# A change to a kernel

A Trainium2 kernel in raw Bass. Each change is traced through the code before it is run; then its result is given, and at the end why.

## The inputs

From the reference program:

~~~python
kernel_name = 'mk_metaformer_d4_conv_nhwc768_r4_90e6b5'
~~~

The reference program's inputs, by name, type and shape:

~~~text
x: float32 [1, 16, 16, 192]
L0_conv_wq: float32 [12, 16, 192]
L0_conv_bq: float32 [12, 16]
L0_conv_wk: float32 [12, 16, 192]
L0_conv_bk: float32 [12, 16]
L0_conv_wv: float32 [12, 16, 192]
L0_conv_bv: float32 [12, 16]
L0_conv_rel_pos_h: float32 [31, 16]
L0_conv_rel_pos_w: float32 [31, 16]
L0_conv_proj_w: float32 [192, 192]
L0_conv_proj_b: float32 [192]
L0_ffn_Wg: float32 [192, 8]
L0_ffn_W1: float32 [8, 192, 768]
L0_ffn_b1: float32 [8, 768]
L0_ffn_W2: float32 [8, 768, 192]
L0_ffn_b2: float32 [8, 192]
L1_conv_qkv_w: float32 [192, 576]
L1_conv_qkv_b: float32 [576]
L1_conv_proj_w: float32 [192, 192]
L1_conv_proj_b: float32 [192]
L1_conv_rel_pos_h: float32 [63, 16]
L1_conv_rel_pos_w: float32 [63, 16]
L1_ffn_Wr: float32 [192, 8]
L1_ffn_br: float32 [8]
L1_ffn_Wfc: float32 [8, 192, 768]
L1_ffn_bfc: float32 [8, 768]
L1_ffn_Wproj: float32 [8, 768, 192]
L1_ffn_bproj: float32 [8, 192]
L2_conv_qkv_w: float32 [192, 576]
L2_conv_qkv_b: float32 [576]
L2_conv_proj_w: float32 [192, 192]
L2_conv_proj_b: float32 [192]
L2_conv_rel_pos_h: float32 [63, 16]
L2_conv_rel_pos_w: float32 [63, 16]
L2_ffn_ln1_w: float32 [192]
L2_ffn_ln2_w: float32 [192]
L2_ffn_c_attn_w: float32 [576, 192]
L2_ffn_c_proj_w: float32 [192, 192]
L2_ffn_w_g: float32 [8, 192]
L2_ffn_c_fc: float32 [8, 192, 768]
L2_ffn_c_proj_e: float32 [8, 768, 192]
L3_conv_gate_w: float32 [8, 192]
L3_conv_w1: float32 [8, 768, 192]
L3_conv_b1: float32 [8, 768]
L3_conv_w2: float32 [8, 192, 768]
L3_conv_b2: float32 [8, 192]
L3_conv_ws1: float32 [768, 192]
L3_conv_bs1: float32 [768]
L3_conv_ws2: float32 [192, 768]
L3_conv_bs2: float32 [192]
L3_ffn_Wg_s: float32 [1, 192, 384]
L3_ffn_Wu_s: float32 [1, 192, 384]
L3_ffn_Wd_s: float32 [1, 384, 192]
L3_ffn_Wg_r: float32 [8, 192, 384]
L3_ffn_Wu_r: float32 [8, 192, 384]
L3_ffn_Wd_r: float32 [8, 384, 192]
L3_ffn_W_router: float32 [192, 8]
L3_ffn_expert_bias: float32 [8]
~~~

## The kernel

This version passes the check below. Parts that the changes do not touch are left out, as marked.

~~~python
from contextlib import ExitStack
import concourse.bass as bass
from concourse import mybir
F32 = mybir.dt.float32
F32R = mybir.dt.float32r
U32 = mybir.dt.uint32
ALU = mybir.AluOpType
ACT = mybir.ActivationFunctionType
AX = mybir.AxisListType
P = 128
SIDE = 16
T = SIDE * SIDE
TT = T // P
C = 192
KC = 2
CH = C // KC
CR = C - P
NH = 12
HD = C // NH
SLOT = 64
PAIRS = NH // 2
GROUPS = NH // 4
REL = 2 * SIDE - 1
RELS = 2 * REL
RELW = RELS * NH
RELH = RELW // KC
E = 8
HB = 3
CAP = 64
NEG = -3.0e38
CONST = {}
_at = 0
for _name, _n in (("ident", P), ("earlier", P), ("ones", P), ("iota", E), ("onehot", TT * 2 * SIDE), ("rowhot", TT * SIDE), ("places", 64),
                  ("causal", P)):
    CONST[_name] = slice(_at, _at + _n)
    _at += _n
CONST_W = _at
ATTN = (dict(rel=True, eps=1e-6), dict(rel=True, eps=1e-6), dict(rel=True, eps=1e-6), dict(rel=False, eps=1e-5))
MOE = (
# ... lines 40 to 45 left out
BASE = [sum(m["n"] for m in MOE[:i] if not m["cap"]) for i in range(len(MOE) + 1)]
EP = E // 2
SHIFT = (0, 0, 0, 0, 1)
USED = ((0, 0), (4, 4), (8, 8), (9, 9), (14, 13))
FUNC = {"relu": ACT.Relu, "gelu_tanh": ACT.Gelu_apprx_tanh, "gelu": ACT.Gelu, "glu": ACT.Silu}
BLOCKS = (("attn", 0), ("moe", 0), ("attn", 1), ("moe", 1), ("attn", 2), ("attn", 3), ("moe", 2), ("moe", 3), ("moe", 4))
LN_WEIGHT = {("attn", 3): 0, ("moe", 2): 1}
def metaformer_kernel(nc, a, out):
    ctx = ExitStack()
    with ctx:
        def sb(name, shape, dt=F32):
            return ctx.enter_context(nc.sbuf_tensor(name, shape, dt))
        def sem(name):
            return ctx.enter_context(nc.semaphore(name))
# ... lines 60 to 68 left out
        xT = sb("xT", [P, KC, T])
        consts = sb("consts", [P, CONST_W])
        ident = consts[:, CONST["ident"]]
        wqkv = sb("wqkv", [CH, 4, KC, 3 * C])
        wproj = sb("wproj", [P, 4, GROUPS, C])
        bqkv = sb("bqkv", [P, 3, 3 * C])
        bproj = sb("bproj", [P, 3, C])
# ... lines 76 to 79 left out
        relall = sb("relall", [P, TT, RELS, NH])
        rel = sb("rel", [P, TT, 2, SIDE, NH])
        q_st = sb("q_st", [P, TT, NH, SLOT])
        k_st = sb("k_st", [P, TT, NH, SLOT])
# ... lines 84 to 96 left out
        w2 = [sb(f"w2_{s}", [P, 2 * HB * C]) for s in range(4)]
        w1 += [wqkv[:, :, :, :].rearrange("p i c n -> p (i c n)")[:, k * KC * 768:(k + 1) * KC * 768] for k in range(2)]
        w2 += [wproj[:, :, :, :].rearrange("p i g n -> p (i g n)")[:, 0:2 * HB * C],
               bqkv[:, :, :].rearrange("p i n -> p (i n)")[:, 0:2 * HB * C]]
        w1 += [kT[:, :, :, :].rearrange("p a h t -> p (a h t)")[:, k * KC * 768:(k + 1) * KC * 768] for k in range(2)]
        w2 += [qT[:, :, :].rearrange("p a t -> p (a t)")[:, 0:2 * HB * C],
               relall[:, :, :, :].rearrange("p t r n -> p (t r n)")[:, 0:2 * HB * C]]
        wr = sb("wr", [P, 5, KC, E])
        rbias = sb("rbias", [P, 2, TT, E])
        b1 = sb("b1", [P, 3, 9 * 2 * HB])
        b2 = sb("b2", [9, 3, C])
        lnw = sb("lnw", [CH, 2, KC])
        w1_hi, w1_lo = sb("w1_hi", [P, KC, 768], F32R), sb("w1_lo", [P, KC, 768], F32R)
        xT_hi, xT_lo = sb("xT_hi", [P, KC, T], F32R), sb("xT_lo", [P, T], F32R)
        hid = sb("hid", [P, 2 * HB, T])
        silu_g = sb("silu_g", [P, HB, T])
        logits = sb("logits", [P, TT, E])
        top8 = sb("top8", [P, TT, 8])
        top_i = sb("top_i", [P, TT, 8], U32)
        top_f = sb("top_f", [P, TT, 2])
        nmax_l = sb("nmax_l", [P, TT])
        expl = sb("expl", [P, TT, E])
        first = sb("first", [P, TT, E])
        sel = sb("sel", [P, TT, E])
        chosen = sb("chosen", [P, TT, E])
        den = sb("den", [P, TT])
        rden = sb("rden", [P, TT])
        place = sb("place", [P, TT, E])
        gates = sb("gates", [P, TT, E + 1])
        gT = sb("gT", [E + 1, T])
        disp = probs[:, 0].rearrange("p t h k -> p t (h k)")
        comb = probs[:, 1].rearrange("p t h k -> p t (h k)")
        combT = pT[:, 0].rearrange("p t h k -> p (t h) k")
        xdT = pT[0:CH, 1].rearrange("p t h k -> p t (h k)")
        hplaceT = hid[:, 0:HB, :].rearrange("p c t -> p (c t)")
        scratch = nc.dram_tensor("rel_scratch", [3, T, RELW], F32, kind="Internal").ap()
        bank = [ctx.enter_context(nc.psum_tensor(f"bank{i}", [P, 512], F32)) for i in range(8)]
        B_QT0, B_QK, B_REL, B_V = 0, (1, 2), (3, 4, 5, 6), 7
        B_KT, B_QT = (0, 1, 2), (3, 4, 5)
        B_S, B_PT, B_O, B_PROJ = ((6, 7), (0, 1)), (2, 3), (4, 5, 4), (6, 7)
        B_H, B_Y, B_R, B_B2 = (0, 1, 2), (3, 4), 5, 6
        B_LN, B_WARM = (7, 6), 0
        B_XD, B_HP, B_HT, B_YP, B_SUM = (0, 1), ((0, 1), (2, 3)), (5, 6), 7, 4
        x_in, c_in = sem("x_in"), sem("consts_in")
        aw_in = [sem(f"attn_weights_in{i}") for i in range(4)]
        mw_in = [sem(f"moe_small_in{i}") for i in range(5)]
        w1_in = [sem(f"expert_w1_in{s}") for s in range(8)]
        w2_in = [sem(f"expert_w2_in{s}") for s in range(8)]
        rel_out = [sem(f"rel_to_dram{t}") for t in range(TT)]
        rel_in = [sem(f"rel_from_dram{t}") for t in range(TT)]
        y_out = sem("result_out")
        dve_own, pool_own = sem("dve_own"), sem("pool_own")
        pool_ready, warm_ready = sem("pool_constants_ready"), sem("warm_up_operand_ready")
        kst_ready = sem("k_onehots_ready")
        var_ready, rstd_ready, xn_ready = sem("var_ready"), sem("rstd_ready"), sem("xn_ready")
        xT_psum, xT_act, xT_dve = sem("xT_psum"), sem("xT_act"), sem("xT_dve")
        qTs_psum, qTs_ready = sem("qTs_psum"), sem("qTs_ready")
        qk_psum, k_ready = sem("qk_psum"), sem("k_ready")
        rel_psum, rel_dve, rel_act = sem("rel_psum"), sem("rel_copied_dve"), sem("rel_copied_act")
        q_ready, q_rel_ready, q_clear = sem("q_ready"), sem("q_rel_ready"), sem("q_rel_cleared")
        kw_psum, kw_act, kw_dve = sem("keys_w_psum"), sem("keys_w_act"), sem("keys_w_dve")
        v_psum, v_ready = sem("v_psum"), sem("v_ready")
        kT_psum, kT_dve, kT_act = sem("kT_psum"), sem("kT_dve"), sem("kT_act")
        qT_psum, qT_dve, qT_act = sem("qT_psum"), sem("qT_dve"), sem("qT_act")
        s_psum, nmax_ready, exp_ready = sem("scores_psum"), sem("nmax_ready"), sem("exp_ready")
        rinv_ready, p_ready, p_ready_dve = sem("rinv_ready"), sem("probs_ready"), sem("probs_ready_dve")
        pT_psum, pT_dve, pT_act = sem("pT_psum"), sem("pT_dve"), sem("pT_act")
        o_psum, o_ready = sem("o_psum"), sem("o_ready")
        proj_psum = sem("proj_psum")
        r_psum, negm_ready, expl_ready = sem("router_psum"), sem("neg_logit_max_ready"), sem("exp_logits_ready")
        sel_ready, pos_psum, gates_ready = sem("selection_ready"), sem("positions_psum"), sem("gates_ready")
        gT_psum, gT_ready, b2_psum = sem("gatesT_psum"), sem("gatesT_ready"), sem("b2_psum")
        h_psum, h_ready = sem("hidden_psum"), sem("hidden_ready")
        silu_ready, glu_ready = sem("silu_ready"), sem("glu_ready")
        xT_hi_ready, xT_lo_ready = sem("xT_high_ready"), sem("xT_low_ready")
        w1_hi_ready, w1_lo_ready = sem("w1_high_ready"), sem("w1_low_ready")
        disp_ready, comb_ready = sem("dispatch_ready"), sem("combine_ready")
        xd_psum, xd_act, xd_dve = sem("dispatched_psum"), sem("dispatched_act"), sem("dispatched_dve")
        combT_psum, combT_act, combT_dve = sem("combT_psum"), sem("combT_act"), sem("combT_dve")
        hp_psum, hp_ready = sem("pair_hidden_psum"), sem("pair_hidden_ready")
        hpT_psum, hpT_act, hpT_dve = sem("pair_hiddenT_psum"), sem("pair_hiddenT_act"), sem("pair_hiddenT_dve")
        yp_psum, yp_ready, sum_psum = sem("pair_out_psum"), sem("pair_out_ready"), sem("sum_psum")
        y_psum, acc_done = sem("expert_out_psum"), sem("expert_out_added")
        def w1_cols(w, b):
            w = w[:, :] if len(w.shape) == 2 else w[:, :, :].rearrange("p k n -> p (k n)")
            return w.rearrange("p (k n) -> p k n", k=KC)[:, :, b * 2 * P:(b + 1) * 2 * P]
        def ln_bank(t, rows):
            return bank[B_LN[t]][0:rows, 0:KC * P].rearrange("p (k n) -> p k n", k=KC)
        def keys_of(n, t):
            return (t + 1) * P if n == 3 else T
        def scores_bank(n, p, t):
            return bank[B_S[p % 2][t]][:, :].rearrange("p (h k) -> p h k", h=2)[:, :, 0:keys_of(n, t)]
        def split_count(m):
            return m + 1 if m < 2 else m
        def rel_ap(i, t, along):
            step_h, step_w = SIDE * RELW, RELW
            if along == 0:
                first_at, step_h = t * (SIDE // TT) * NH, step_h + NH
            else:
                first_at, step_w = REL * NH, step_w + NH
            return bass.AP(scratch.tensor, i * T * RELW + t * P * RELW + first_at,
                           [[step_h, SIDE // TT], [step_w, SIDE], [1, SIDE * NH]])
        def sides(n):
            return 1 if n == 0 else 2
        def rel_copies(n, t):
            return sum(TT * sides(i) for i in range(n)) + (t + 1) * sides(n)
        def kw_bank(i, row):
            return bank[B_REL[i]][row:row + SIDE, 0:3 * P].rearrange("p (a k) -> p a k", a=3)
        def kw_rows(i, head):
            row = head * SLOT + HD + SIDE
            return kT[row:row + SIDE, 3 * (i // 2):3 * (i // 2) + 3, head, (i % 2) * P:(i % 2 + 1) * P]
        block = ctx.enter_context(nc.Block())
        @block.sync
        def _(sp):
            def load_expert(m, j, i):
                e = 2 * j + i
                s = e if m == 2 else (i + SHIFT[m]) % 2
                first = isinstance(j, int) and j == 0
                last = 2 * j + BASE[m] + i - 1
                two_slots = s < 2 and not (first and m in (0, 3))
                if s in (4, 5):
                    sp.wait_ge(qk_psum, 3 * TT)
                elif s in (6, 7):
                    sp.wait_ge(s_psum, len(ATTN) * PAIRS * TT)
                elif m == 3 and first:
                    sp.wait_ge(yp_psum, 1)
                elif two_slots:
                    sp.wait_ge(w1_lo_ready, 3 * last)
                n2 = a[f"M{m}_w2"].shape[2]
                sp.dma_start(w1[s][0:a[f"M{m}_w1"].shape[1], :], a[f"M{m}_w1"][bass.ds(e, 1)].rearrange("a p n -> (a p) n"))\
                    .then_inc(w1_in[s], 16)
                if two_slots:
                    sp.wait_ge(y_psum, 2 * last)
                sp.dma_start(w2[s][:, 0:n2], a[f"M{m}_w2"][bass.ds(e, 1)].rearrange("a p n -> (a p) n"))\
                    .then_inc(w2_in[s], 16)
            def load_attn(i):
                sp.dma_start(wqkv[:, i], a[f"A{i}_wqkv"]).then_inc(aw_in[i], 16)
                sp.dma_start(wproj[:, i], a[f"A{i}_wproj"]).then_inc(aw_in[i], 16)
                if ATTN[i]["rel"]:
                    sp.dma_start(bq_col[:, i], a[f"A{i}_bq"]).then_inc(aw_in[i], 16)
                    sp.dma_start(reltab[:, i], a[f"A{i}_reltab"]).then_inc(aw_in[i], 16)
                    sp.dma_start(bqkv[:, i], a[f"A{i}_bqkv"].partition_broadcast(P)).then_inc(aw_in[i], 16)
                    sp.dma_start(bproj[:, i], a[f"A{i}_bproj"].partition_broadcast(P)).then_inc(aw_in[i], 16)
            def load_small(m):
                sp.dma_start(wr[0:a[f"M{m}_wr"].shape[0], m], a[f"M{m}_wr"]).then_inc(mw_in[m], 16)
                if MOE[m]["rbias"]:
                    for t in range(TT):
                        sp.dma_start(rbias[:, m // 4, t], a[f"M{m}_rbias"].partition_broadcast(P)).then_inc(mw_in[m], 16)
                if MOE[m]["b"]:
                    n = MOE[m]["n"]
                    k = (0, 1, None, 2)[m]
                    sp.dma_start(b1[:, k, 0:n * 2 * HB], a[f"M{m}_b1"]).then_inc(mw_in[m], 16)
                    sp.dma_start(b2[0:n, k], a[f"M{m}_b2"]).then_inc(mw_in[m], 16)
            sp.dma_start(x[:, :, :], a["x"].rearrange("(t p) c -> p t c", p=P)).then_inc(x_in, 16)
            sp.dma_start(consts[:, :], a["consts"]).then_inc(c_in, 16)
            load_attn(0)
            load_small(0)
            for kind, n in BLOCKS:
                if kind == "attn":
                    if n < 3:
                        if n == 2:
                            load_expert(2, 1, 0)
                            load_expert(2, 1, 1)
                        for i in range(2):
                            load_expert(n, 0, i)
                        if n < 2:
                            load_attn(n + 1)
                            load_small(n + 1)
                        else:
                            load_attn(3)
                            for m in (2, 3, 4):
                                load_small(m)
                            sp.dma_start(lnw[:, :, :], a["lnw"]).then_inc(mw_in[2], 16)
                    if ATTN[n]["rel"]:
                        for t in range(TT):
                            sp.wait_ge(rel_dve, TT * n + t + 1)
                            sp.wait_ge(rel_act, TT * n + t + 1)
                            offsets = sides(n) * REL
                            sp.dma_start(scratch[n, t * P:(t + 1) * P, 0:offsets * NH],
                                         relall[:, t, 0:offsets].rearrange("p r n -> p (r n)")).then_inc(rel_out[t], 16)
                        for t in range(TT):
                            sp.wait_ge(rel_out[t], 16 * (n + 1))
                            for along in range(sides(n)):
                                sp.dma_start(rel[:, t, along].rearrange("p r n -> p (r n)"), rel_ap(n, t, along))\
                                    .then_inc(rel_in[t], 16)
                    if n == 2:
                        for e in (4, 5):
                            load_expert(2, e // 2, e % 2)
                else:
                    if n > 2:
                        for i in range(2):
                            load_expert(n, 0, i)
                    if n == 2:
                        for e in (6, 7):
                            load_expert(n, e // 2, e % 2)
                        continue
                    with sp.Fori(1, E // 2) as j:
                        for i in range(2):
                            load_expert(n, j, i)
                    if MOE[n]["n"] > E:
                        load_expert(n, E // 2, 0)
            sp.wait_ge(acc_done, 2 * BASE[-1])
            sp.dma_start(out.rearrange("(t p) c -> p t c", p=P), x[:, :, :]).then_inc(y_out, 16)
            sp.wait_ge(y_out, 16)
        @block.gpsimd
        def _(pool):
            own = [0]
            def then(ins):
                own[0] += 1
                ins.then_inc(pool_own, 1)
            def ln(n):
                pool.wait_ge(var_ready, n + 1)
                pool.tensor_tensor(rstd[:, :], var_eps[:, :], minus_half[:, :], ALU.pow).then_inc(rstd_ready, 1)
            pool.memset(minus_half[:, :], -0.5).then_inc(pool_own, 1)
            pool.wait_ge(pool_own, 1)
            ln(0)
            pool.memset(q_st[:, :, :, :], 0.0).then_inc(pool_ready, 1)
            pool.memset(k_st[:, :, :, :], 0.0).then_inc(pool_ready, 1)
            pool.memset(v_st[:, :, :, :], 0.0).then_inc(pool_ready, 1)
            pool.memset(kT[:, :, :, :], 0.0).then_inc(pool_ready, 1)
            pool.memset(gates[:, :, E:E + 1], 1.0).then_inc(pool_ready, 1)
            pool.wait_ge(c_in, 16)
            pool.wait_ge(pool_ready, 2)
            for t in range(TT):
                at = CONST["onehot"].start + t * 2 * SIDE
                oh = consts[:, at:at + 2 * SIDE].unsqueeze(1).broadcast_to([P, NH, 2 * SIDE])
                pool.tensor_copy(k_st[:, t, :, HD:HD + 2 * SIDE], oh).then_inc(kst_ready, 1)
                at = CONST["rowhot"].start + t * SIDE
                oh = consts[:, at:at + SIDE].unsqueeze(1).broadcast_to([P, NH, SIDE])
                pool.tensor_copy(q_st[:, t, :, HD + SIDE:HD + 2 * SIDE], oh).then_inc(kst_ready, 1)
            def attn(n):
                if not ATTN[n]["rel"]:
                    pool.wait_ge(qT_psum, 3 * n)
                    pool.memset(q_st[:, :, :, HD:HD + 2 * SIDE], 0.0).then_inc(q_clear, 1)
                for p in range(PAIRS):
                    g = n * PAIRS + p
                    for t in range(1 if p == 0 else 0, TT):
                        pool.wait_ge(rinv_ready, TT * g + t + 1)
                        keys = keys_of(n, t)
                        pr = probs[:, p % 2, t, :, 0:keys]
                        pool.tensor_tensor(pr, pr, rinv[:, p % 2, t].unsqueeze(2).broadcast_to([P, 2, keys]), ALU.mult)\
                            .then_inc(p_ready, 1)
# ... lines 339 to 360 left out
        def _(act):
            def x_transposed(k, weight):
# ... lines 363 to 371 left out
                for c in range(KC if weight is not None else 0):
                    act.wait_ge(mw_in[2], 32)
                    ins = act.activation(xT[0:CH, c, 0:P], ln_bank(0, CH)[:, c], ACT.Copy, scale=lnw[:, weight, c:c + 1])
                if weight is None:
                    ins = act.activation(xT[0:rows, :, 0:P], ln_bank(0, rows), ACT.Copy)
                ins.then_inc(xT_act, 1)
            def attn(n):
                if ATTN[n]["rel"]:
                    for t in range(TT):
                        act.wait_ge(rel_psum, 4 * n + 2 * t + 2)
                        offsets = sides(n) * REL
                        act.activation(relall[:, t, 0:offsets, NH // 2:NH],
                                       bank[B_REL[2 * t + 1]][:, 0:offsets * NH // 2].rearrange("p (r n) -> p r n", n=NH // 2),
                                       ACT.Copy).then_inc(rel_act, 1)
                if n == 0:
                    act.wait_ge(pool_ready, 4)
                    for i in range(4):
                        act.wait_ge(kw_psum, i + 1)
                        act.activation(kw_rows(i, 0), kw_bank(i, HD + SIDE), ACT.Copy).then_inc(kw_act, 1)
                rows = HD + SIDE if n == 0 else SLOT
                for b in range(3):
                    act.wait_ge(kT_psum, 3 * n + b + 1)
                    act.activation(kT[0:rows, 2 * b:2 * b + 2, 0, :],
                                   bank[B_KT[b]][0:rows, :].rearrange("p (a t) -> p a t", a=2), ACT.Copy).then_inc(kT_act, 1)
                for b in (0, 2):
                    act.wait_ge(qT_psum, 3 * n + b + 1)
                    act.activation(qT[:, 2 * b:2 * b + 2, :].rearrange("p a t -> p (a t)"), bank[B_QT[b]][:, :], ACT.Copy).then_inc(qT_act, 1)
                def exps(p):
                    for t in range(TT):
                        act.wait_ge(nmax_ready, 2 * (n * PAIRS + p) + t + 1)
                        for h in range(2):
                            act.activation(probs[:, p % 2, t, h, 0:keys_of(n, t)], scores_bank(n, p, t)[:, h], ACT.Exp, bias=nmax[:, p % 2, t, h:h + 1],
                                           accum_out=rsum[:, p % 2, t, h:h + 1]).then_inc(exp_ready, 1)
                def outputs(g):
                    act.wait_ge(o_psum, n * PAIRS + 2 * (g + 1))
                    act.activation(oT[:, g, :], bank[B_O[g]][:, 0:T], ACT.Copy).then_inc(o_ready, 1)
                exps(0)
                exps(1)
                for p in range(PAIRS):
                    act.wait_ge(pT_psum, n * PAIRS + p + 1)
                    act.activation(pT[:, p % 2, 0].rearrange("p h t -> p (h t)"), bank[B_PT[0]][:, :], ACT.Copy).then_inc(pT_act, 1)
                    if p + 2 < PAIRS:
                        exps(p + 2)
                    if p and p % 2 == 0:
                        outputs(p // 2 - 1)
                outputs(GROUPS - 1)
            def split(m, j, i, b):
                s = (i + SHIFT[m]) % 2
                if b == 0:
                    act.wait_ge(w1_in[s], 16 * (j + USED[m][s] + 1))
                act.activation(w1_cols(w1_hi, b), w1_cols(w1[s], b), ACT.Copy).then_inc(w1_hi_ready, 1)
            def places():
                act.wait_ge(xd_psum, 1)
                act.activation(xdT[:, 0], bank[B_XD[0]][0:CH, :], ACT.Copy, scale=lnw[:, 1, 0:1]).then_inc(xd_act, 1)
                def gelu(ep):
                    for b in range(2):
                        act.wait_ge(hp_psum, 2 * ep + b + 1)
                        if ep and b:
                            act.wait_ge(hpT_psum, 2 * ep)
                        act.activation(hplace[:, b * 384:(b + 1) * 384], bank[B_HP[ep % 2][b]][:, 0:384], ACT.Gelu)\
                            .then_inc(hp_ready, 1)
# ... lines 433 to 440 left out
            def moe(m, k):
# ... lines 442 to 445 left out
                if cfg["b"]:
                    act.wait_ge(mw_in[m], {0: 48, 1: 80, 3: 48}[m])
                def expert(j, i, last=False):
                    g = BASE[m] + i
                    for b in range(HB):
                        act.wait_ge(h_psum, 3 * (2 * j + g) + b + 1)
                        if cfg["act"] == "glu":
                            act.activation(silu_g[:, b, :], bank[B_H[b]][:, 0:T], ACT.Silu).then_inc(silu_ready, 1)
                        elif not cfg["b"]:
                            act.activation(hid[:, 2 * b:2 * b + 2, :].rearrange("p c t -> p (c t)"), bank[B_H[b]][:, :],
                                           FUNC[cfg["act"]]).then_inc(h_ready, 1)
# ... lines 457 to 461 left out
                                                     FUNC[cfg["act"]], bias=b1[:, kb, bass.ds(at, 1)])
                            ins.then_inc(h_ready, 1)
                        if not last:
                            split(m, j + i, 1 - i, b)
                if cfg["cap"]:
                    return places()
                expert(0, 0)
                if cfg["b"]:
                    kb = (0, 1, None, 2)[m]
                    act.wait_ge(gT_psum, kb + 1)
                    act.activation(gT[0:cfg["n"], :], bank[B_R][0:cfg["n"], T:2 * T], ACT.Copy).then_inc(gT_ready, 1)
                expert(0, 1)
                with act.Fori(1, (cfg["n"] - 1) // 2) as j:
                    for i in range(2):
                        expert(j, i)
                if cfg["n"] > E:
                    expert(E // 2, 0, last=True)
                else:
                    expert(E // 2 - 1, 0)
                    expert(E // 2 - 1, 1, last=True)
            k = 0
            for kind, n in BLOCKS:
                if kind == "moe" and n != 2:
                    for b in range(HB):
                        split(n, 0, 0, b)
                x_transposed(k, LN_WEIGHT.get((kind, n)))
                if kind == "attn":
                    attn(n)
                else:
                    moe(n, k)
                k += 1
        @block.tensor
        def _(pe):
            def x_transposed(k, n):
                wide = P if BLOCKS[k][0] == "moe" and BLOCKS[k][1] != 2 else CH
                stay_warm(9 if BLOCKS[k] == ("attn", 3) else 5)
                if k == 0:
                    pe.wait_ge(c_in, 16)
                for t in range(TT):
                    pe.wait_ge(xn_ready, 2 * n + t + 1)
                    for c in range(KC):
                        ins = pe.transpose(bank[B_LN[t]][0:wide, c * P:(c + 1) * P], xn[:, t, c * wide:(c + 1) * wide], ident)
                    ins.then_inc(xT_psum, 1)
                stay_warm(2 if BLOCKS[k][0] == "moe" else 1)
            def stay_warm(times, b=B_WARM):
                for _ in range(times):
                    pe.matmul(bank[b][:, 0:T], warm[:, 0:P], warm[:, :], start=True, stop=True)
            def attn(n, k):
                pe.wait_ge(aw_in[n], 96 if ATTN[n]["rel"] else 32)
                pe.wait_ge(xT_act, k + 1)
                pe.wait_ge(xT_dve, k + 1)
                if ATTN[n]["rel"]:
                    for h in range(KC):
                        for c in range(KC):
                            ins = pe.matmul(bank[B_QT0][0:CH, h * T:(h + 1) * T], wqkv[:, n, c, h * CH:(h + 1) * CH],
                                            xT[0:CH, c, :], start=(c == 0), stop=(c == KC - 1))
                    ins.then_inc(qTs_psum, 1)
                def values():
                    for t in range(TT):
                        for c in range(KC):
                            ins = pe.matmul(bank[B_V][:, t * C:(t + 1) * C], xT[0:CH, c, t * P:(t + 1) * P],
                                            wqkv[:, n, c, 2 * C:3 * C], start=(c == 0), stop=(c == KC - 1))
                    ins.then_inc(v_psum, 1)
                if ATTN[n]["rel"]:
                    values()
                if ATTN[n]["rel"]:
                    pe.wait_ge(qTs_ready, 2 * (n + 1))
                    for t in range(TT):
                        for h in range(KC):
                            cols = sides(n) * REL * NH // 2
                            pe.matmul(bank[B_REL[2 * t + h]][:, 0:cols], qTs[:, h, t * P:(t + 1) * P], reltab[:, n, 0:cols],
                                      start=True, stop=True).then_inc(rel_psum, 1)
                for t in range(TT):
                    for c in range(KC):
                        ins = pe.matmul(bank[B_QK[t]][:, 0:2 * C], xT[0:CH, c, t * P:(t + 1) * P], wqkv[:, n, c, 0:2 * C],
                                        start=(c == 0), stop=(c == KC - 1))
                    ins.then_inc(qk_psum, 1)
                if not ATTN[n]["rel"]:
                    values()
                if n == 0:
                    pe.wait_ge(rel_dve, TT)
                    pe.wait_ge(rel_act, TT)
                    for i in range(4):
                        half, key_rows = i // 2, range(i % 2 * (SIDE // 2), (i % 2 + 1) * (SIDE // 2))
                        for kh in key_rows:
                            tokens = qTs[:, half, :].rearrange("p (h w) -> p w h", w=SIDE)[:, kh, :]
                            offsets = reltab[:, 0, (REL + SIDE - 1 - kh) * NH // 2:(REL + 2 * SIDE - 1 - kh) * NH // 2]\
                                .rearrange("p (r a h) -> p h r a", r=SIDE, h=2)
                            for head in range(2):
                                row = head * SLOT + HD + SIDE
                                at = (kh - key_rows[0]) * SIDE
                                ins = pe.matmul(kw_bank(i, row)[:, :, at:at + SIDE].rearrange("p a k -> p k a"), tokens,
                                                offsets[:, head], start=True, stop=True)
                        ins.then_inc(kw_psum, 1)
                if n == 0:
                    pe.wait_ge(kst_ready, 2 * TT)
                pe.wait_ge(k_ready, TT * (n + 1))
                for b in range(3):
                    if b == 1:
                        pe.wait_ge(q_ready, TT * (n + 1))
                    for p in range(2):
                        for t in range(TT):
                            h = 2 * (2 * b + p)
                            ins = pe.transpose(bank[B_KT[b]][:, p * T + t * P:p * T + (t + 1) * P],
                                               k_st[:, t, h:h + 2, :].rearrange("p h s -> p (h s)"), ident)
                    ins.then_inc(kT_psum, 1)
                pe.wait_ge(v_ready, n + 1)
                stay_warm(3 if n < 3 else 0, B_V)
                if n == 0:
                    pe.wait_ge(kw_act, 4)
                    pe.wait_ge(kw_dve, 4)
                if ATTN[n]["rel"]:
                    pe.wait_ge(q_rel_ready, rel_copies(n, TT - 1))
                else:
                    pe.wait_ge(q_clear, 1)
                for b in range(3):
                    for p in range(2):
                        for t in range(TT):
                            h = 2 * (2 * b + p)
                            ins = pe.transpose(bank[B_QT[b]][:, p * T + t * P:p * T + (t + 1) * P],
                                               q_st[:, t, h:h + 2, :].rearrange("p h s -> p (h s)"), ident)
                    ins.then_inc(qT_psum, 1)
                def scores(p):
# ... lines 585 to 596 left out
                def project(g):
                    pe.wait_ge(o_ready, GROUPS * n + g + 1)
                    for t in range(TT):
                        ins = pe.matmul(bank[B_PROJ[t]][:, 0:C], oT[:, g, t * P:(t + 1) * P], wproj[:, n, g, :],
                                        start=(g == 0), stop=(g == GROUPS - 1))
                        if g == GROUPS - 1:
                            ins.then_inc(proj_psum, 1)
                scores(0)
                scores(1)
                def probs_transposed(p):
# ... lines 607 to 609 left out
                    for t in range(TT):
# ... lines 611 to 614 left out
                        for h in range(2):
                            for kt in range(keys_of(n, t) // P):
                                ins = pe.transpose(bank[B_PT[kt]][:, h * T + t * P:h * T + (t + 1) * P],
                                                   probs[:, p % 2, t, h, kt * P:(kt + 1) * P], ident)
                    ins.then_inc(pT_psum, 1)
                def values_summed(p):
# ... lines 621 to 648 left out
            def places():
                stay_warm(5)
                pe.wait_ge(sel_ready, 1)
                earlier, ones = consts[:, CONST["earlier"]], consts[:, CONST["ones"]]
                pe.matmul(bank[B_R][:, 64:64 + E], earlier, sel[:, 0, :], start=True, stop=True)
                pe.matmul(bank[B_R][:, 64 + E:64 + 2 * E], ones, sel[:, 0, :], start=True, stop=False)
# ... lines 655 to 678 left out
                def add(ep):
                    pe.wait_ge(yp_ready, ep + 1)
                    if ep == 0:
                        pe.wait_ge(combT_act, 1)
                        pe.wait_ge(combT_dve, 1)
                    for t in range(TT):
                        ins = pe.matmul(bank[B_SUM][:, t * C:(t + 1) * C], combT[:, ep, t * P:(t + 1) * P], yplace[:, :],
                                        start=(ep == 0 and t == 0), stop=(ep == EP - 1), skip_group_check=True)
                    if ep == EP - 1:
                        ins.then_inc(sum_psum, 1)
# ... lines 689 to 693 left out
                for b in range(2):
                    for p in range(2):
                        for t in range(TT):
                            ep = 2 * b + p
                            ins = pe.transpose(bank[B_HT[b]][:, p * T + t * P:p * T + (t + 1) * P],
                                               comb[:, t, ep * P:(ep + 1) * P], ident)
                    ins.then_inc(combT_psum, 1)
                for ep in range(EP):
                    if ep + 1 < EP:
                        up(ep + 1)
                    for b in range(2):
# ... lines 705 to 709 left out
                        for c in range(HB):
                            ins = pe.transpose(bank[B_HT[b]][:, c * P:(c + 1) * P],
                                               hplace[:, (b * HB + c) * P:(b * HB + c + 1) * P], ident)
                        ins.then_inc(hpT_psum, 1)
                    if ep:
# ... lines 715 to 727 left out
            def moe(m, k):
                cfg = MOE[m]
                pe.wait_ge(mw_in[m], {0: 48, 1: 80, 2: 32, 3: 48, 4: 48}[m])
                def router():
                    pe.wait_ge(xT_act, k + 1)
                    pe.wait_ge(xT_dve, k + 1)
                    for t in range(TT):
                        for c in range(KC):
                            rows = CH if cfg["cap"] else (P, CR)[c]
                            ins = pe.matmul(bank[B_R][:, t * E:(t + 1) * E], xT[0:rows, c, t * P:(t + 1) * P],
                                            wr[0:rows, m, c, :], start=(c == 0), stop=(c == KC - 1))
                    ins.then_inc(r_psum, 1)
                def expert(j, i):
# ... lines 741 to 762 left out
                    for c in range(nc2):
                        if glu:
                            pe.wait_ge(glu_ready, 3 * (2 * j + g - BASE[4]) + c + 1)
                        elif c % 2 == 0:
                            pe.wait_ge(h_ready, 3 * (2 * j + g) + c // 2 + 1)
                        for t in range(TT):
# ... lines 769 to 775 left out
                for i in range(2):
                    expert(0, i)
                    if cfg["b"]:
                        kb = (0, 1, None, 2)[m]
                        n = cfg["n"]
                        if i == 0:
                            pe.wait_ge(gates_ready, m + 1)
                            for t in range(TT):
                                ins = pe.transpose(bank[B_R][0:n, T + t * P:T + (t + 1) * P], gates[:, t, 0:n], ident)
                            ins.then_inc(gT_psum, 1)
                        else:
# ... lines 787 to 805 left out
        def _(dve):
            own = [0]
            def then(ins):
                own[0] += 1
                ins.then_inc(dve_own, 1)
            def settle():
                dve.wait_ge(dve_own, own[0])
# ... lines 813 to 817 left out
                settle()
                for t in range(TT):
                    then(dve.bn_aggr(moments[:, t, :], stats[:, t, :]))
                settle()
                dve.tensor_scalar(var_eps[:, :], moments[:, :, 1], eps, None, ALU.add).then_inc(var_ready, 1)
                if m is not None:
                    split(m, 0, 0, 0)
                dve.wait_ge(rstd_ready, n + 1)
                for t in range(TT):
                    ins = dve.tensor_scalar(dst[:, t, 0:C], src[:, t, :], moments[:, t, 0:1], rstd[:, t:t + 1],
                                            ALU.subtract, ALU.mult)
                    if twice:
                        ins = dve.tensor_scalar(dst[:, t, C:], src[:, t, P:], moments[:, t, 0:1], rstd[:, t:t + 1],
                                                ALU.subtract, ALU.mult)
                    ins.then_inc(xn_ready, 1)
            def x_transposed(k, weight):
                kind, n = BLOCKS[k]
                split_too = kind == "moe" and not MOE[n]["cap"]
                rows = P if split_too else CH
                for t in range(TT if split_too else 0):
                    dve.wait_ge(xT_hi_ready, TT * (split_count(n) - 1) + t + 1)
                    tok = slice(t * P, (t + 1) * P)
                    dve.tensor_tensor(xT_lo[:, tok], ln_bank(t, P)[:, 0], xT_hi[:, 0, tok].bitcast(F32), ALU.subtract)
                    dve.tensor_tensor(xT_hi[CR:P, 1, tok], ln_bank(t, P)[CR:P, 1], xT_hi[CR:P, 1, tok].bitcast(F32), ALU.subtract)\
                        .then_inc(xT_lo_ready, 1)
                dve.wait_ge(xT_psum, TT * (k + 1))
                for c in range(KC if weight is not None else 0):
                    dve.wait_ge(mw_in[2], 32)
                    ins = dve.tensor_scalar(xT[0:CH, c, P:T], ln_bank(1, CH)[:, c], lnw[:, weight, c:c + 1], None, ALU.mult)
                if weight is None:
                    ins = dve.tensor_copy(xT[0:rows, :, P:T], ln_bank(1, rows))
                ins.then_inc(xT_dve, 1)
            def attn(n):
                src = tln if n == 3 else x
                scale = float(HD) ** -0.5
                heads = "p (h d) -> p h d"
                if ATTN[n]["rel"]:
                    dve.wait_ge(aw_in[n], 96)
                    then(dve.tensor_scalar(bq4[:, n, :], bqkv[:, n, 0:C], scale, None, ALU.mult))
                    dve.wait_ge(qTs_psum, n + 1)
                    for h in range(KC):
                        dve.tensor_scalar(qTs[:, h, :], bank[B_QT0][0:CH, h * T:(h + 1) * T], bq_col[:, n, h:h + 1], None, ALU.add)\
                            .then_inc(qTs_ready, 1)
                    settle()
                if n == 0:
                    dve.wait_ge(pool_ready, 5)
                def values():
                    dve.wait_ge(v_psum, n + 1)
                    for t in range(TT):
                        vp = bank[B_V][:, t * C:(t + 1) * C].rearrange(heads, h=NH)
                        if ATTN[n]["rel"]:
                            ins = dve.tensor_tensor(v_st[:, t, :, 0:HD], vp, bqkv[:, n, 2 * C:3 * C].rearrange(heads, h=NH), ALU.add)
                        else:
                            ins = dve.tensor_copy(v_st[:, t, :, 0:HD], vp)
                    ins.then_inc(v_ready, 1)
                if ATTN[n]["rel"]:
                    values()
                if ATTN[n]["rel"]:
                    for t in range(TT):
                        dve.wait_ge(rel_psum, 4 * n + 2 * t + 1)
                        offsets = sides(n) * REL
                        dve.tensor_copy(relall[:, t, 0:offsets, 0:NH // 2],
                                        bank[B_REL[2 * t]][:, 0:offsets * NH // 2].rearrange("p (r n) -> p r n", n=NH // 2))\
                            .then_inc(rel_dve, 1)
                for t in range(TT):
                    dve.wait_ge(qk_psum, TT * n + t + 1)
                    kp = bank[B_QK[t]][:, C:2 * C].rearrange(heads, h=NH)
                    if ATTN[n]["rel"]:
                        ins = dve.tensor_tensor(k_st[:, t, :, 0:HD], kp, bqkv[:, n, C:2 * C].rearrange(heads, h=NH), ALU.add)
                    else:
                        ins = dve.tensor_copy(k_st[:, t, :, 0:HD], kp)
                    ins.then_inc(k_ready, 1)
                for t in range(TT):
                    qp = bank[B_QK[t]][:, 0:C].rearrange(heads, h=NH)
                    if ATTN[n]["rel"]:
                        ins = dve.scalar_tensor_tensor(q_st[:, t, :, 0:HD], qp, scale, bq4[:, n, :].rearrange(heads, h=NH),
                                                       ALU.mult, ALU.add)
                    else:
                        ins = dve.tensor_scalar(q_st[:, t, :, 0:HD], qp, scale, None, ALU.mult)
                    ins.then_inc(q_ready, 1)
                if not ATTN[n]["rel"]:
                    values()
                for i in range(4 if n == 0 else 0):
# ... lines 901 to 903 left out
                for b in range(3):
                    dve.wait_ge(kT_psum, 3 * n + b + 1)
                    dve.tensor_copy(kT[SLOT:SLOT + rows, 2 * b:2 * b + 2, 1, :],
                                    bank[B_KT[b]][SLOT:SLOT + rows, :].rearrange("p (a t) -> p a t", a=2)).then_inc(kT_dve, 1)
                for t in range(TT if ATTN[n]["rel"] else 0):
                    dve.wait_ge(rel_in[t], 16 * sum(sides(i) for i in range(n + 1)))
                    for along in range(sides(n)):
                        dve.tensor_copy(q_st[:, t, :, HD + along * SIDE:HD + (along + 1) * SIDE],
                                        rel[:, t, along].rearrange("p r n -> p n r")).then_inc(q_rel_ready, 1)
                if ATTN[n]["rel"]:
                    for t in range(TT):
                        then(dve.tensor_tensor(xb[:, t, :], src[:, t, :], bproj[:, n, :], ALU.add))
                dve.wait_ge(qT_psum, 3 * n + 2)
                dve.tensor_copy(qT[:, 2:4, :].rearrange("p a t -> p (a t)"), bank[B_QT[1]][:, :]).then_inc(qT_dve, 1)
                def row_max(p, *tiles):
                    for t in tiles or range(TT):
                        dve.wait_ge(s_psum, 2 * (n * PAIRS + p) + t + 1)
                        s = scores_bank(n, p, t)
                        if n == 3:
                            mask = consts[:, CONST["causal"]].unsqueeze(1).broadcast_to([P, 2, P])
                            own_keys = s[:, :, t * P:(t + 1) * P]
                            then(dve.tensor_tensor(own_keys, own_keys, mask, ALU.add))
                            settle()
                        dve.tensor_reduce(nmax[:, p % 2, t, :], s, AX.X, ALU.max, negate=True).then_inc(nmax_ready, 1)
                def recip(p, t):
                    dve.wait_ge(exp_ready, 4 * (n * PAIRS + p) + 2 * (t + 1))
                    dve.reciprocal(rinv[:, p % 2, t], rsum[:, p % 2, t]).then_inc(rinv_ready, 1)
# ... lines 931 to 959 left out
            def split(m, j, i, b):
                s = (i + SHIFT[m]) % 2
                dve.wait_ge(w1_hi_ready, 3 * (2 * j + BASE[m] + i) + b + 1)
                dve.tensor_tensor(w1_cols(w1_lo, b), w1_cols(w1[s], b), w1_cols(w1_hi, b).bitcast(F32), ALU.subtract)\
                    .then_inc(w1_lo_ready, 1)
            def moe(m):
                cfg = MOE[m]
                iota = consts[:, CONST["iota"]]
                dve.wait_ge(r_psum, m + 1)
                lp = bank[B_R][:, 0:TT * E].rearrange("p (t e) -> p t e", t=TT)
                if cfg["rbias"]:
                    dve.wait_ge(mw_in[m], {1: 80, 4: 48}[m])
                    then(dve.tensor_tensor(logits[:, :, :], lp, rbias[:, m // 4], ALU.add))
                else:
# ... lines 974 to 996 left out
                if cfg["cap"]:
# ... lines 998 to 1001 left out
                    for t in range(TT):
                        dve.tensor_tensor(disp[:, t].rearrange("p (e c) -> p e c", e=E),
                                          consts[:, CONST["places"]].unsqueeze(1).broadcast_to([P, E, CAP]),
                                          place[:, t, :].unsqueeze(2).broadcast_to([P, E, CAP]), ALU.is_equal)\
                            .then_inc(disp_ready, 1)
# ... lines 1007 to 1020 left out
                def hidden(j, i, last=False):
                    for b in range(HB):
                        if cfg["act"] == "glu":
                            dve.wait_ge(silu_ready, 3 * (2 * j + i) + b + 1)
                            dve.tensor_tensor(hid[:, b, :], silu_g[:, b, :], bank[B_H[b]][:, T:2 * T], ALU.mult)\
                                .then_inc(glu_ready, 1)
                        if not last:
                            split(m, j + i, 1 - i, b)
                def add(j, i):
                    g = BASE[m] + i
                    for t in range(TT):
                        dve.wait_ge(y_psum, 2 * (2 * j + g) + t + 1)
                        dve.scalar_tensor_tensor(x[:, t, :], bank[B_Y[t]][:, 0:C], gates[:, t, bass.ds(2 * j + i, 1)],
                                                 x[:, t, :], ALU.mult, ALU.add).then_inc(acc_done, 1)
                if cfg["cap"]:
                    then(dve.tensor_tensor(x[:, :, :], x[:, :, :], tln[:, :, :], ALU.add))
                    dve.wait_ge(xd_psum, 1)
                    dve.tensor_scalar(xdT[:, 1], bank[B_XD[1]][0:CH, :], lnw[:, 1, 1:2], None, ALU.mult).then_inc(xd_dve, 1)
                    dve.wait_ge(combT_psum, 1)
                    dve.tensor_copy(combT[:, 0:2, :].rearrange("p a t -> p (a t)"), bank[B_HT[0]][:, :]).then_inc(combT_dve, 1)
# ... lines 1041 to 1071 left out
            dve.memset(warm[:, :], 1.0).then_inc(warm_ready, 1)
            dve.wait_ge(x_in, 16)
            nln, at = 0, None
            for k, (kind, n) in enumerate(BLOCKS):
                if (kind, n) == ("attn", 3):
# ... lines 1077 to 1079 left out
                    ln(nln, tln, 1e-5)
                elif (kind, n) == ("moe", 2):
                    ln(nln, tln, 1e-5, src_at=at)
                else:
                    ln(nln, x, (ATTN if kind == "attn" else MOE)[n]["eps"], twice=kind == "moe", m=n if kind == "moe" else None,
                       src_at=at)
                nln += 1
# ... lines 1087 to 1090 left out
def _layout(i):
    import numpy as np
    def rows(w):
        return np.ascontiguousarray(w.reshape(KC, CH, -1).transpose(1, 0, 2))
    def heads_padded(w):
        p = np.zeros((GROUPS, 4, 32, w.shape[1]), w.dtype)
        p[:, :, :HD] = w.reshape(GROUPS, 4, HD, -1)
        return np.ascontiguousarray(p.reshape(GROUPS, P, -1).transpose(1, 0, 2))
    def rel_table(th, tw, n):
        t = np.zeros((NH // KC, HD, RELS, NH // KC), th.dtype)
        tw = tw[:REL]
        both = np.concatenate([th[:REL], tw if n else tw[::-1]], 0).T
        for h in range(NH // KC):
            t[h, :, :, h] = both
        return np.ascontiguousarray(t.reshape(CH, RELH))
    def rows_twice(w):
        return np.ascontiguousarray(np.stack([w[:P], np.concatenate([w[P:], w[P:]], 0)], 1))
    def up_twice(w):
        return np.stack([rows_twice(v).reshape(P, -1) for v in w], 0)
    def up(w):
        return np.ascontiguousarray(w.reshape(w.shape[0], KC, CH, -1).transpose(0, 2, 1, 3).reshape(w.shape[0], CH, -1))
    def down(w):
        n = w.shape[0]
        return np.ascontiguousarray(w.reshape(n, -1, P, C).transpose(0, 2, 1, 3).reshape(n, P, -1))
    def cols(b):
        return np.ascontiguousarray(b.reshape(b.shape[0], -1, P).transpose(2, 0, 1).reshape(P, -1))
# ... lines 1117 to 1121 left out
    for n in range(4):
        a[f"A{n}_wqkv"] = rows(qkv[n])
        a[f"A{n}_wproj"] = heads_padded(proj[n])
        if n < 3:
            a[f"A{n}_bqkv"] = bias[n]
# ... lines 1127 to 1144 left out
    a["M3_b2"] = np.concatenate([i["L3_conv_b2"], i["L3_conv_bs2"][None]], 0)
    a["lnw"] = np.ascontiguousarray(np.stack([i["L2_ffn_ln1_w"], i["L2_ffn_ln2_w"]], 0).reshape(2, KC, CH).transpose(2, 0, 1))
    c = np.zeros((P, CONST_W), np.float32)
    c[:, CONST["ident"]] = np.eye(P)
    c[:, CONST["earlier"]] = np.triu(np.ones((P, P)), 1)
    c[:, CONST["ones"]] = 1.0
    c[:, CONST["iota"]] = np.arange(E)
    c[:, CONST["places"]] = np.arange(1, CAP + 1)
    tok = np.arange(T)
    hot = np.zeros((T, 2, SIDE), np.float32)
    hot[tok, 0, SIDE - 1 - tok // SIDE] = 1.0
    hot[tok, 1, SIDE - 1 - tok % SIDE] = 1.0
    c[:, CONST["onehot"]] = hot.reshape(TT, P, 2 * SIDE).transpose(1, 0, 2).reshape(P, -1)
    row = (tok[:, None] // SIDE == np.arange(SIDE)).astype(np.float32)
    c[:, CONST["rowhot"]] = row.reshape(TT, P, SIDE).transpose(1, 0, 2).reshape(P, -1)
    c[:, CONST["causal"]] = np.where(tok[None, :P] > tok[:P, None], np.float32(NEG), np.float32(0.0))
    a["consts"] = c
    return a
def kernel(**inputs):
# ... lines 1164 to 1169 left out
    for name, v in _layout({k: _np.asarray(v) for k, v in inputs.items()}).items():
        v = _np.ascontiguousarray(v)
        arrays[f"in_{name}_dram"] = v
        args[name] = nc.dram_tensor(f"in_{name}_dram", v.shape, _mybir.dt.from_np(v.dtype), kind="ExternalInput").ap()
    out = nc.dram_tensor("out_dram", (T, C), F32, kind="ExternalOutput").ap()
# ... lines 1175 to 1178 left out
~~~

## The check

Each version is built for the chip and then run in the instruction-level simulator with its race detector on. The run must end, and the outputs must be finite and agree with the reference within bounds. A version can fail by a data race, a semaphore race, a deadlock, NaN or inf, wrong values, a read of memory that it has not written, or a refusal by the build. The simulator fills memory that was never written with NaN and refuses most reads of bytes that still belong to an earlier tile. The race detector takes semaphore waits and drains, with what follows from them, as order. Queue order serves between TensorE's matmuls and transposes, except in the row-tile case below; on another engine it does not order a compute instruction's write after an earlier compute instruction's read, whatever the distance. It also counts as data races, when nothing orders them, two engines on one PSUM bank and 32-partition quadrant, reads included; two matmuls from different row tiles of one tiling mode into one bank and quadrant; and two Pool instructions in which different Q7 cores both read or both write the same 16 partitions, the cores being counted from each operand's start partition. A wait on an engine's compute instruction covers its earlier compute instructions. Most reads of SBUF or PSUM bytes last written under another tensor's name are refused, padding included.

## Change 1, to the kernel above

~~~diff
--- before.py
+++ after.py
@@ -137,7 +137,7 @@
         B_H, B_Y, B_R, B_B2 = (0, 1, 2), (3, 4), 5, 6
         B_LN, B_WARM = (7, 6), 0
         B_XD, B_HP, B_HT, B_YP, B_SUM = (0, 1), ((0, 1), (2, 3)), (5, 6), 7, 4
-        x_in, c_in = sem("x_in"), sem("consts_in")
+        x_in, ident_in, c_in, wqkv0_in = sem("x_in"), sem("identity_in"), sem("consts_in"), sem("first_wqkv_in")
         aw_in = [sem(f"attn_weights_in{i}") for i in range(4)]
         mw_in = [sem(f"moe_small_in{i}") for i in range(5)]
         w1_in = [sem(f"expert_w1_in{s}") for s in range(8)]
@@ -230,13 +230,14 @@
                 sp.dma_start(w2[s][:, 0:n2], a[f"M{m}_w2"][bass.ds(e, 1)].rearrange("a p n -> (a p) n"))\
                     .then_inc(w2_in[s], 16)
             def load_attn(i):
-                sp.dma_start(wqkv[:, i], a[f"A{i}_wqkv"]).then_inc(aw_in[i], 16)
-                sp.dma_start(wproj[:, i], a[f"A{i}_wproj"]).then_inc(aw_in[i], 16)
+                if i:
+                    sp.dma_start(wqkv[:, i], a[f"A{i}_wqkv"]).then_inc(aw_in[i], 16)
                 if ATTN[i]["rel"]:
                     sp.dma_start(bq_col[:, i], a[f"A{i}_bq"]).then_inc(aw_in[i], 16)
                     sp.dma_start(reltab[:, i], a[f"A{i}_reltab"]).then_inc(aw_in[i], 16)
                     sp.dma_start(bqkv[:, i], a[f"A{i}_bqkv"].partition_broadcast(P)).then_inc(aw_in[i], 16)
                     sp.dma_start(bproj[:, i], a[f"A{i}_bproj"].partition_broadcast(P)).then_inc(aw_in[i], 16)
+                sp.dma_start(wproj[:, i], a[f"A{i}_wproj"]).then_inc(aw_in[i], 16)
             def load_small(m):
                 sp.dma_start(wr[0:a[f"M{m}_wr"].shape[0], m], a[f"M{m}_wr"]).then_inc(mw_in[m], 16)
                 if MOE[m]["rbias"]:
@@ -248,25 +249,13 @@
                     sp.dma_start(b1[:, k, 0:n * 2 * HB], a[f"M{m}_b1"]).then_inc(mw_in[m], 16)
                     sp.dma_start(b2[0:n, k], a[f"M{m}_b2"]).then_inc(mw_in[m], 16)
             sp.dma_start(x[:, :, :], a["x"].rearrange("(t p) c -> p t c", p=P)).then_inc(x_in, 16)
-            sp.dma_start(consts[:, :], a["consts"]).then_inc(c_in, 16)
+            sp.dma_start(ident, a["consts"][:, CONST["ident"]]).then_inc(ident_in, 16)
+            sp.dma_start(wqkv[:, 0], a["A0_wqkv"]).then_inc(wqkv0_in, 16)
             load_attn(0)
+            sp.dma_start(consts[:, P:], a["consts"][:, P:]).then_inc(c_in, 16)
             load_small(0)
             for kind, n in BLOCKS:
                 if kind == "attn":
-                    if n < 3:
-                        if n == 2:
-                            load_expert(2, 1, 0)
-                            load_expert(2, 1, 1)
-                        for i in range(2):
-                            load_expert(n, 0, i)
-                        if n < 2:
-                            load_attn(n + 1)
-                            load_small(n + 1)
-                        else:
-                            load_attn(3)
-                            for m in (2, 3, 4):
-                                load_small(m)
-                            sp.dma_start(lnw[:, :, :], a["lnw"]).then_inc(mw_in[2], 16)
                     if ATTN[n]["rel"]:
                         for t in range(TT):
                             sp.wait_ge(rel_dve, TT * n + t + 1)
@@ -279,8 +268,17 @@
                             for along in range(sides(n)):
                                 sp.dma_start(rel[:, t, along].rearrange("p r n -> p (r n)"), rel_ap(n, t, along))\
                                     .then_inc(rel_in[t], 16)
-                    if n == 2:
-                        for e in (4, 5):
+                    if n < 2:
+                        for i in range(2):
+                            load_expert(n, 0, i)
+                        load_attn(n + 1)
+                        load_small(n + 1)
+                    elif n == 2:
+                        load_attn(3)
+                        for m in (2, 3, 4):
+                            load_small(m)
+                        sp.dma_start(lnw[:, :, :], a["lnw"]).then_inc(mw_in[2], 16)
+                        for e in range(6):
                             load_expert(2, e // 2, e % 2)
                 else:
                     if n > 2:
@@ -496,7 +494,7 @@
                 wide = P if BLOCKS[k][0] == "moe" and BLOCKS[k][1] != 2 else CH
                 stay_warm(9 if BLOCKS[k] == ("attn", 3) else 5)
                 if k == 0:
-                    pe.wait_ge(c_in, 16)
+                    pe.wait_ge(ident_in, 16)
                 for t in range(TT):
                     pe.wait_ge(xn_ready, 2 * n + t + 1)
                     for c in range(KC):
@@ -507,7 +505,10 @@
                 for _ in range(times):
                     pe.matmul(bank[b][:, 0:T], warm[:, 0:P], warm[:, :], start=True, stop=True)
             def attn(n, k):
-                pe.wait_ge(aw_in[n], 96 if ATTN[n]["rel"] else 32)
+                if n == 0:
+                    pe.wait_ge(wqkv0_in, 16)
+                else:
+                    pe.wait_ge(aw_in[n], 96 if ATTN[n]["rel"] else 32)
                 pe.wait_ge(xT_act, k + 1)
                 pe.wait_ge(xT_dve, k + 1)
                 if ATTN[n]["rel"]:
@@ -525,6 +526,8 @@
                 if ATTN[n]["rel"]:
                     values()
                 if ATTN[n]["rel"]:
+                    if n == 0:
+                        pe.wait_ge(aw_in[0], 80)
                     pe.wait_ge(qTs_ready, 2 * (n + 1))
                     for t in range(TT):
                         for h in range(KC):
@@ -852,7 +855,7 @@
                 scale = float(HD) ** -0.5
                 heads = "p (h d) -> p h d"
                 if ATTN[n]["rel"]:
-                    dve.wait_ge(aw_in[n], 96)
+                    dve.wait_ge(aw_in[n], 96 if n else 80)
                     then(dve.tensor_scalar(bq4[:, n, :], bqkv[:, n, 0:C], scale, None, ALU.mult))
                     dve.wait_ge(qTs_psum, n + 1)
                     for h in range(KC):
~~~

### Trace

1. The diff, in order.
- Semaphores: `ident_in` and `wqkv0_in` are added.
- `load_attn`: the `wqkv` DMA is skipped for i = 0, and the `wproj` DMA moves to the end.
- Head of the SP stream: `consts` is split into `ident` (columns 0 to 127, `ident_in`) and `consts[:, P:]` (`c_in`). `wqkv[:, 0]` gets its own DMA.
- Attention blocks on SP: expert, attention and small loads move behind the `rel` exchange. For n = 2 the experts are loaded as 0 to 5 in order.
- PE: the first transpose waits on `ident_in`; attention 0 waits on `wqkv0_in`, then on `aw_in[0]` at 80 before the `reltab` matmuls.
- DVE: attention 0 waits on `aw_in[0]` at 80.

2. Can 80 be met by the wrong increments? For i = 0, `load_attn` issues `bq_col`, `reltab`, `bqkv`, `bproj` and `wproj`: five DMAs, 5 × 16 = 80. So 80 is the full total, and every one has landed when it is reached. The Trainium skill's DMA page warns that an intermediate count says nothing about which bytes have landed; 80 is not intermediate. For i = 1 and 2 the six DMAs give 96, and the wait is 96. For i = 3 only `wqkv` and `wproj` count, 32 against 32. The reordering inside `load_attn` changes no total.

3. Who reads layer-0 attention weights before the new waits?
- `wqkv[:, 0]`: PE, in the `qTs`, `values()` and QK matmuls, all after `pe.wait_ge(wqkv0_in, 16)`. One DMA, one increment of 16.
- `reltab[:, 0]`: the rel matmuls and the later `kw_bank` matmuls, both behind `pe.wait_ge(aw_in[0], 80)`.
- `wproj[:, 0]`: `project`, later still on PE, behind the same wait.
- `bqkv`, `bq_col`, `bproj`: DVE, behind its own wait at 80, which precedes `bq4`, `qTs`, `values` and `xb`.

The two `values()` orders match: PE's only needs `wqkv` and `xT`, and DVE's bias add comes after the 80. Closed.

4. Is every reader of `consts` still covered? `CONST["ident"]` is columns 0 to 127, since it is first with width P. The rest starts at P, so the two DMAs are disjoint and cover the whole tensor.
- PE transposes read `ident`, and the first comes after `pe.wait_ge(ident_in, 16)`; later ones follow in PE's program order.
- Pool reads `onehot` and `rowhot` after `pool.wait_ge(c_in, 16)`, all in the second piece.
- PE reads `earlier` and `ones` in `places`, and DVE reads `iota`, `places` and `causal`, with no printed `c_in` wait of their own. Formerly PE's wait covered them. Is anything left?

5. Following that question: Pool's four copies each increment `kst_ready` after the `c_in` wait, so it reaches 4 = `2 * TT`. PE waits `kst_ready` at 4 in attention 0 before the `k_st` transposes, which raise `kT_psum`. DVE waits `kT_psum` at 1 in the same attention. So `c_in` reaches PE and DVE inside block 0, while `iota` is first read in MoE 0 and `causal` in attention 3. Between `ident_in` and that point the printed PE operands in `consts` are only `ident`. The printed ACT lines do not read `consts`.

6. Can the SP stream now deadlock, since it blocks on the `rel` exchange before loading experts?
- n = 0: SP waits `rel_dve` 1, 2 and `rel_act` 1, 2. These need x, `ident`, `wqkv[:, 0]`, the five layer-0 DMAs and Pool's memsets. All the DMAs are issued before the wait. DVE's `pool_ready` 5 needs memsets that precede Pool's `c_in` wait. No expert weight is needed: ACT and DVE split only for MoE blocks.
- n = 1: it needs `aw_in[1]`, issued in the n = 0 block. MoE 0 before it needs `mw_in[0]` at 48 (`wr`, `b1`, `b2`, issued at the head), experts 0 and 1 from the n = 0 block, and the Fori loads, which precede on SP.
- n = 2: `aw_in[2]` is issued in the n = 1 block, with MoE 1's experts 0 and 1 and `mw_in[1]`. MoE 1's `split` never reaches into MoE 2, as its last expert skips it.
- Attention 3 needs `aw_in[3]` and `mw_in[2]` at 32 (`wr` plus `lnw`), issued in n = 2 after its exchange; nothing in attention 2's exchange waits on them.

No cycle appears.

7. Do the moved expert loads overwrite live bytes or shift slot counts?
- n = 0: slots 0 and 1, `first and m in (0, 3)`, no wait; these are first writes.
- n = 1: the waits on `w1_lo_ready` at `3 * last` and `y_psum` at `2 * last` are unchanged; moving the write later only adds order.
- n = 2: e = 0 and 1 keep those waits with `last` = BASE[2] − 1 and BASE[2], counts that MoE 1's end supplies. e = 2 and 3 use slots 2 and 3, with `two_slots` false. e = 4 and 5 still wait `qk_psum` at 6. Each slot receives one load as before, so `w1_in` and `w2_in` totals and `USED` hold.

8. Is the alias of slots 4 and 5 on `wqkv` safe with the separate layer-0 DMA? `w1[4]` and `w1[5]` cover columns 0 to 3071 of 4608; layer 3 starts at 3456, so its freshly issued `wqkv` is clear. `w2[4]` covers `wproj` columns 0 to 1151, layers 0 and 1; layer 3 starts at 1728. The older DMA into layer 0 is ordered before the overwrite: PE waited `wqkv0_in`, and SP waits `qk_psum` at 6, after attention 2's QK matmuls. PE's layer-0 wait at 80 likewise covers `wproj[:, 0]` and `bqkv[:, 0]`. DVE's bias reads of layers 0 and 1 reached PE through `k_ready` and `v_ready` before that. No overlap stands.

9. Are the new DMAs legal? `ident` is an SBUF slice with 128 partitions and a contiguous 128-element row. The DRAM slice has runs of 512 bytes. `consts[:, P:]` likewise keeps the partition in dim 0. Same dtype and SP queue, so no cast. Two more semaphores: the printed list is roughly a hundred, below the 256 on the core that the Trainium skill's overview gives, of which some are reserved. No SBUF or PSUM is added.

10. Left-out lines of `attn`, `x_transposed` and `moe` could hold another wait on `aw_in[0]` or `c_in`; none is printed, and the diff leaves them alone. The riskiest access is DVE's and PE's use of `consts` beyond `ident` without a direct wait; `pe.wait_ge(kst_ready, 2 * TT)`, behind Pool's `c_in` wait, closes it. The totals 80, 96 and 32 match, and SP's new order feeds each wait. The forecast is a pass.

Verdict before the run: it passes the check (chance of passing: 94 in 100).

### Result

The version failed with a semaphore race.

~~~text
SemaphoreRace: Activation (I-1138) waits for semaphore $110 moe_small_in2 >= 32, which can be met by SP (I-222) (incremented it to 32) and also by SP (I-229) (incremented it to 48): on hardware the wait may pass after either.
~~~

## Trying a fix

Activation's wait for moe_small_in2 at 32 is met by SP I-222, while SP I-229 brings 48. In the n = 1 block, load_small(n + 1) loads wr for m = 2 and gives 16. The n = 2 block loads it again through (2, 3, 4), which gives 32, and lnw gives 48, seven DMAs later. So 32 can pass before lnw lands. The duplicate is older; the change exposed it by moving the n = 2 loads behind the rel exchange, whose rel_in completions likely ordered lnw before the readers. A repair can make 32 the full total. Dropping the second wr load does so for the ACT, DVE and PE waits together; raising each wait to 48 would keep a needless DMA. No other small or attention load is printed twice.

~~~diff
--- before.py
+++ after.py
@@ -276,5 +276,5 @@
                     elif n == 2:
                         load_attn(3)
-                        for m in (2, 3, 4):
+                        for m in (3, 4):
                             load_small(m)
                         sp.dma_start(lnw[:, :, :], a["lnw"]).then_inc(mw_in[2], 16)
~~~

With m = 2 loaded once, wr gives 16 in the n = 1 block and lnw gives 32, so every printed wait at 32 needs both to land. The totals of moe_small_in3 and moe_small_in4 stay at 48. The data in wr is unchanged, since the dropped DMA repeated it. The remaining risk is a second access that the old position of the loads ordered, hidden in left-out lines; the printed weight readers have waits at full totals. Chance of passing: 88 in 100.

The patched version passed the check.

The run confirms that the semaphore race is gone and that no other fault shows in the check; the patched version was not run on a chip. The patch cures the fault: 32 is now the full total of `mw_in[2]`. It gives up only a repeated load of the same `wr` data, and the change's new load order stays. Waits at 48 in place of 32 would be another mend, which no run tested.

## Why change 1 failed

For DMA increments, a wait is safe against one that it did not count only if that increment is ordered before the wait, after the wait, or after the increments that it counted. The settled semaphore rule says so, and the `lnw` increment was none of these. The Trainium skill's DMA page agrees that an intermediate count does not tell which bytes landed.

Before the change, `lnw` was issued ahead of attention 2's `rel` exchange. SP's wait on `rel_out` came behind it, so attention 3 was reached only with all 48 counted, likely on the chip too. On a chip the failing version's ACT or DVE could read `lnw` before it arrives (not run).

The trace in hindsight. Step 6 went wrong: "`mw_in[2]` at 32 (`wr` plus `lnw`), issued in n = 2". It took the wait constant as the full total without listing the increments. Step 2 had done that listing, but for `aw_in` only.

Running `load_small(n + 1)` and the later loop over all values of n, with `lnw`, would have given 48 against a wait of 32. Asking what ordered `lnw` before attention 3 in the old position would then have shown that the moved block lost the `rel` exchange behind it. The patched version passes with the listing that step 6 assumed.

Step 6 is also false in placing `mw_in[1]` in the n = 1 block: `load_small(1)` is issued at n = 0. Step 10's "The totals 80, 96 and 32 match" holds for `aw_in`, as step 2 lists them, but not for the wait of 32 on `mw_in[2]`, so its forecast of a pass was wrong.

To carry over. When loads move past a wait on the issuing queue, list every increment of each semaphore they raise, over all loop trips. A wait below the full total may have been safe only through a later DMA's completion that the move takes away.
